# A change to a kernel

A Trainium2 kernel in raw Bass. Each change is traced through the code before it is run; then its result is given, and at the end why.

## The inputs

From the reference program:

~~~python
kernel_name = 'mk_flamingo_gated_d1_seqx_r2_1afa08'
~~~

The reference program's inputs, by name, type and shape:

~~~text
x: float32 [4, 2048, 512]
ctx_1024: float32 [4, 77, 512]
g_xattn: float32 [1]
g_ffn: float32 [1]
L0_xattn_ln_gamma: float32 [512]
L0_xattn_ln_beta: float32 [512]
L0_xattn_w_q: float32 [512, 1024]
L0_xattn_w_kv: float32 [512, 2048]
L0_xattn_w_out: float32 [1024, 512]
L0_xattn_b_out: float32 [512]
L0_xattn_gate: float32 [1]
L0_ffn_gate_w: float32 [10, 512]
L0_ffn_gate_b: float32 [10]
L0_ffn_expert_w: float32 [8, 512, 512]
L0_ffn_expert_b: float32 [8, 512]
~~~

## The kernel

This version passes the check below. Parts that the changes do not touch are left out, as marked.

~~~python
from contextlib import ExitStack
import concourse.bass as bass
from concourse import mybir
from concourse.alu_op_type import AluOpType as ALU
F32 = mybir.dt.float32
F16 = mybir.dt.float16
I32 = mybir.dt.int32
U32 = mybir.dt.uint32
ACT = mybir.ActivationFunctionType
AX_X = mybir.AxisListType.X
P = 128
D = 512
DT = D // P
HEADS = 16
DH = 64
INNER = HEADS * DH
PAIRS = INNER // P
BATCH = 4
SEQ = 2048
KEYS = 77
TOKENS = BATCH * SEQ
TILES = TOKENS // P
TPB = SEQ // P
COLS = HEADS * KEYS
KT = -(-COLS // P)
# ... lines 26 to 28 left out
BANK_HEADS = (6, 5, 5)
HEAD0 = (0, 6, 11)
PT_GROUPS = ((0, 4), (4, 8), (8, 10))
EPS = 1e-5
EXPERTS = 8
GATES = EXPERTS + 2
TOP_K = 2
# ... lines 36 to 39 left out
TABLE_ROWS = TABLE_TILES * P
# ... lines 41 to 53 left out
PRODUCTS = ((0, 0), (0, 1), (1, 0))
REGION = DT * 2 * COLS
# ... lines 56 to 58 left out
def load_u(engine, u_sb, u_dram, b, g):
# ... lines 60 to 62 left out
    yield engine.dma_start(u_sb[:, k0:whole], u[k0 * P:whole * P].rearrange("(k p) l n -> p k l n", p=P))
    if k1 == KT:
        first = (KT - 1) * P
        yield engine.dma_start(u_sb[0:LAST, KT - 1], u[first:COLS, 0:1].broadcast_to([LAST, 2, D]))
        yield engine.dma_start(u_sb[LAST:P, KT - 1, 0], u[first:first + ROOM, 1])
        yield engine.dma_start(u_sb[LAST:LAST_LO, KT - 1, 1], u[first + ROOM:COLS, 1])
class Rows:
    def __init__(self, stack, nc):
        def sb(name, shape, dt=F32):
            return stack.enter_context(nc.sbuf_tensor(name, shape, dt))
        def sem(name):
            return stack.enter_context(nc.semaphore(name))
# ... lines 75 to 84 left out
        self.z_parts = sb("z_parts", [P, 2, 2, D], F16)
        self.zT = sb("zT", [P, 2, 2, DT, P], F16)
        self.gate_parts = sb("gate_parts", [P, DT, 2, GATES], F16)
# ... lines 88 to 95 left out
        self.spread_ready = sem("spread_ready")
        self.rstd_ready = sem("rstd_ready")
        self.z_ready = sem("z_ready")
        self.affine_done = sem("affine_done")
# ... lines 100 to 108 stand in the diff
    MEASURED, NORMALIZED, SPLIT, TURNED, THIRD = 2, 5, 9, 13, 15
    C_SCALE, W16, V_SCALE = 16.0, 64.0, 16.0
    K_SCALE, WQ_SCALE = 2.0, M_SCALE * DH ** -0.5 / 2.0
    KV_CHUNKS, WQ_CHUNKS, WOUT_CHUNKS = 4, 2, 2
    PER_CHUNK = PAIRS // WOUT_CHUNKS
    PAIR_KEYS = 2 * KEYS
    TWOS = PAIRS // 2
    KD = KT // 2
    NU = BATCH * KD
    CK = BATCH * KEYS
    HALVES = (slice(0, DH), slice(DH, P))
    SEQ = [("ctx", n) for n in range(DT // 2)] + [("k", n) for n in range(TWOS)] + [("gates", 0)]
    SEQ += [("wq", n) for n in range(TWOS)]
    SEQ += [("v", n) for n in range(TWOS)] + [("m", n) for n in range(PAIRS)]
    for n in range(NU):
        SEQ += [("u", n)]
        SEQ += [("m", PAIRS + k) for k in range(n * (DT - 1) * PAIRS // NU, (n + 1) * (DT - 1) * PAIRS // NU)]
    AT = {job: n for n, job in enumerate(SEQ)}
    with ExitStack() as stack:
        def sb(name, shape, dt=F32):
            return stack.enter_context(nc.sbuf_tensor(name, shape, dt))
        def sem(name):
            return stack.enter_context(nc.semaphore(name))
        CHUNK = 2 * DT * D
# ... lines 133 to 135 left out
        def as_raw(chunk):
            return chunk.bitcast(F32).rearrange("p (t n) -> p t n", t=DT)
        def as_parts(chunk):
            return chunk.rearrange("p (l t n) -> p l t n", l=2, t=DT)
        k_parts = arena[:, 0:2 * PAIRS * CK].rearrange("p (l m c) -> p l m c", l=2, m=PAIRS)
# ... lines 141 to 144 left out
        ctxT = arena[:, at:at + 2 * DT * CK].rearrange("p (l t c) -> p l t c", l=2, t=DT)
        at = REGION // 2 + CHUNK
        fill = arena[:, at:at + 2 * FILL * 4].bitcast(F32).rearrange("p (r w) -> p r w", w=4)
        ones_row = arena[0:1, at + 2 * FILL * 4:at + 2 * FILL * 4 + KEYS]
        lent = u_sb[:].rearrange("p k l n -> p (k l n)")
        ctx_sb = lent[0:KEYS, 0:2 * BATCH * D].bitcast(F32).rearrange("p (b d) -> p b d", b=BATCH)
        raw_wout = lent[:, 0:2 * PAIRS * D].bitcast(F32).rearrange("p (m n) -> p m n", m=PAIRS)
        at = 2 * PAIRS * D
# ... lines 153 to 155 left out
        wout_parts = sb("wout_parts", [P, PAIRS, 2, D], F16)
        u_stage = sb("u_stage", [P, US, 2, 2, D], F16)
        wq_parts = sb("wq_parts", [P, 2, PAIRS, D], F16)
        bias_parts = sb("bias_parts", [1, 2, D], F16)
        gates, tanhs = row.gates, row.tanhs
        u_gain = sb("u_gain", [P, 1])
        tanh_half = sb("tanh_half", [P, 1])
        banks = [stack.enter_context(nc.psum_tensor(f"fold{i}", [P, 2, 512], F32)) for i in range(NB)]
        ident_in = sem("ident_in")
        ctx_in = sem("ctx_in")
        kv_in = [sem(f"kv_in{i}") for i in range(KV_CHUNKS)]
        wq_in = [sem(f"wq_in{i}") for i in range(WQ_CHUNKS)]
        wout_in = [sem(f"wout_in{i}") for i in range(WOUT_CHUNKS)]
        small_in = sem("small_in")
        gate_rows_in = sem("gate_rows_in")
# ... lines 171 to 182 left out
        hi_ready = sem("hi_ready")
        lo_ready = sem("lo_ready")
# ... lines 185 to 192 left out
        def head_of(to, h):
            return to[:, :, h * KEYS:(h + 1) * KEYS]
        def job(what, n):
            bank = banks[AT[what, n] % NB]
            keys = bank[:, :, 0:CK]
# ... lines 198 to 202 left out
            if what == "gates":
                return [(row.gate_parts[:, :, 0, :], row.gate_parts[:, :, 1, :],
                         bank[:, 0, 0:DT * GATES].rearrange("p (t g) -> p t g", t=DT), G_SCALE)]
            if what == "wq":
                return [(wq_parts[:, 0, two], wq_parts[:, 1, two], bank[:], WQ_SCALE)]
            if what == "v":
                return [(head_of(v_block[half, 0], 4 * n + 2 * k + a), head_of(v_block[half, 1], 4 * n + 2 * k + a),
                         bank[half, k, 0:CK].rearrange("p (b j) -> p b j", b=BATCH), V_SCALE / (C_SCALE * W16))
                        for k in range(2) for a, half in enumerate(HALVES)]
            if what == "m":
                t, m = divmod(n, PAIRS)
                hi, lo = (m_all[:, :, t, part, m * PAIR_KEYS:(m + 1) * PAIR_KEYS].rearrange("p b (a j) -> p a b j", a=2)
# ... lines 215 to 217 left out
            to = u_sb[:, two] if q is None else u_stage[:, q % US]
            return [(to[:, :, 0], to[:, :, 1], bank[:], u_gain[:])]
        def u_pieces(n):
# ... lines 221 to 227 left out
            return [(stage[:, 0], u_sb[:, k]),
                    (stage[0:LAST, 1, 0:1].broadcast_to([LAST, 2, D]), u_sb[0:LAST, k + 1]),
                    (stage[0:ROOM, 1, 1], u_sb[LAST:P, k + 1, 0]),
                    (stage[ROOM:LAST, 1, 1], u_sb[LAST:LAST_LO, k + 1, 1])]
        def u_stores(slot, last):
            return 16 * sum(len(u_pieces(n)) for n in range(NU) if staged(n) in range(slot, last + 1, US))
        row.u_stores = [u_stores(s, NU) for s in range(US)]
        block = stack.enter_context(nc.Block())
        @block.sync
        def _(sp):
            def load_columns(to, src, c, signal):
                sp.dma_start(to, src[:, c * D:(c + 1) * D].rearrange("(t p) n -> p t n", p=P)).then_inc(signal, 16)
            sp.dma_start(ident[:], identity).then_inc(ident_in, 16)
# ... lines 241 to 245 left out
            sp.dma_start(gate_rows[:], gate_w).then_inc(gate_rows_in, 16)
# ... lines 247 to 251 left out
            sp.dma_start(gates[:, 2:3], g_ffn.rearrange("(a b) -> a b", a=1).broadcast_to([P, 1])).then_inc(small_in, 16)
            sp.dma_start(bias[:], b_out.rearrange("(a d) -> a d", a=1)).then_inc(small_in, 16)
            sp.wait_ge(product_ready, AT["ctx", DT // 2 - 1] + 1)
# ... lines 255 to 259 left out
            sp.dma_start(table.rearrange("(p c r) w -> p c (r w)", p=P, c=FILLS),
                         fill.rearrange("p r w -> p (r w)").unsqueeze(1).broadcast_to([P, FILLS, FILL * 4]),
                         ).then_inc(table_clear, 16)
            sp.dma_start(row.gamma[:], ln_gamma.rearrange("(a d) -> a d", a=1).broadcast_to([P, D])).then_inc(
                row.affine_in, 16)
            sp.dma_start(row.beta[:], ln_beta.rearrange("(a d) -> a d", a=1).broadcast_to([P, D])).then_inc(
                row.affine_in, 16)
            for i in range(2):
                sp.dma_start(row.x_ln[:, i, :], x_in[i * P:(i + 1) * P, :]).then_inc(row.x_ln_in[i], 16)
            for n in range(NU):
                if staged(n) is not None:
                    sp.wait_ge(hi_ready, AT["u", n] + 1)
                    sp.wait_ge(lo_ready, AT["u", n] + 1)
                if n == NORMALIZED:
                    for i in range(2):
# ... lines 275 to 284 stand in the diff
            sp.wait_ge(u_stored[0], u_stores(0, 0))
            sp.wait_ge(table_clear, 16)
        @block.tensor
        def _(pe):
            def bank(n):
                if n >= NB:
                    pe.wait_ge(hi_ready, n - NB + 1)
                    pe.wait_ge(lo_ready, n - NB + 1)
                return banks[n % NB]
            def turn_ctx(n, out):
                for t in range(2):
                    for b in range(BATCH):
                        last = pe.transpose(out[:, t, b * KEYS:(b + 1) * KEYS],
                                            ctx_sb[:, b, (2 * n + t) * P:(2 * n + t + 1) * P], ident[0:KEYS, 0:KEYS])
                return last
            def project(m, out):
                c, col = divmod(m * P, D)
                for h in range(2):
                    pe.wait_ge(kvw_hi_ready, 2 * c + h + 1)
                    pe.wait_ge(kvw_lo_ready, 2 * c + h + 1)
                    for k in range(2):
                        for t in range(2 * h, 2 * h + 2):
                            for wp, cp in PRODUCTS:
                                last = pe.matmul(out[:, k, 0:CK], kvw_parts[c][:, wp, t, col + k * P:col + (k + 1) * P],
                                                 ctxT[:, cp, t, :], start=(t == 0 and (wp, cp) == PRODUCTS[0]),
                                                 stop=(t == DT - 1 and (wp, cp) == PRODUCTS[-1]))
                return last
            def turn_gates(out):
                pe.wait_ge(gate_rows_in, 16)
                for t in range(DT):
                    last = pe.transpose(out[:, 0, t * GATES:(t + 1) * GATES], gate_rows[:, t * P:(t + 1) * P],
                                        ident[0:GATES, 0:GATES])
                return last
            def turn_wq(n, out):
                c, col = divmod(2 * n * P, D)
                pe.wait_ge(wq_in[c], 16)
                for k in range(2):
                    for t in range(DT):
                        last = pe.transpose(out[:, k, t * P:(t + 1) * P], raw_wq[c][:, t, col + k * P:col + (k + 1) * P],
                                            ident[:])
                return last
            def multiply_m(n, out):
                t, m = divmod(n, PAIRS)
                for wp, kp in PRODUCTS:
                    for a, half in enumerate(HALVES):
                        last = pe.matmul(out[:, a, 0:CK], wq_parts[half, wp, m, t * P:(t + 1) * P], k_parts[half, kp, m, :],
                                         start=((wp, kp) == PRODUCTS[0]), stop=((wp, kp) == PRODUCTS[-1]))
                return last
            def multiply_u(n, out):
# ... lines 334 to 337 left out
                for k in range(2 * j, 2 * j + 2):
# ... lines 339 to 343 left out
                    for m in range((keys - 1) // PAIR_KEYS, k * P // PAIR_KEYS - 1, -1):
                        mine = P if (m + 1) * PAIR_KEYS >= keys else (m + 1) * PAIR_KEYS - k * P
                        for vp, wp in PRODUCTS:
                            last = pe.matmul(out[0:mine, k - 2 * j, :], v_block[:, vp, b, k * P:k * P + mine],
                                             wout_parts[:, m, wp, :],
                                             start=((vp, wp) == PRODUCTS[0]), stop=((vp, wp) == PRODUCTS[-1]))
                            if k == 0 and (vp, wp) == PRODUCTS[0]:
# ... lines 351 to 356 stand in the diff
                out = bank(at)
                if what == "ctx":
                    last = turn_ctx(n, out)
                elif what == "k":
                    if n == 0:
                        pe.wait_ge(hi_ready, AT["ctx", DT // 2 - 1] + 1)
                        pe.wait_ge(lo_ready, AT["ctx", DT // 2 - 1] + 1)
# ... lines 364 to 368 left out
                elif what == "v":
                    last = project(PAIRS + 2 * n, out)
                elif what == "m":
                    if n < PAIRS:
                        pe.wait_ge(hi_ready, AT["wq", n // 2] + 1)
                        pe.wait_ge(lo_ready, AT["wq", n // 2] + 1)
                    last = multiply_m(n, out)
                else:
                    if n == 0:
                        pe.wait_ge(hi_ready, AT["v", TWOS - 1] + 1)
# ... lines 379 to 384 stand in the diff
        ORDER = [step for job_ in SEQ for step in [job_] + AFTER.get(job_, [])]
        @block.scalar
        def _(act):
            act.wait_ge(row.half_ready, 1)
            act.activation(tanh_half[:], row.minus_half[:], ACT.Tanh)
            for what, n in ORDER:
# ... lines 391 to 395 left out
                if what == "wout":
                    pairs = slice(n * PER_CHUNK, (n + 1) * PER_CHUNK)
                    act.wait_ge(wout_in[n], 16)
                    act.mul(wout_parts[:, pairs, 0, :], raw_wout[:, pairs], W16).then_inc(wout_hi_ready, 1)
# ... lines 400 to 409 left out
                if what == "u":
                    if n == 0:
                        act.wait_ge(gain_ready, 1)
                    if n == SPLIT:
                        for i in range(2):
                            act.wait_ge(row.affine_done, i + 1)
                            act.copy(row.z_parts[:, i, 0, :], row.z[:, i, :]).then_inc(row.z_hi_ready, 1)
# ... lines 417 to 419 left out
                act.wait_ge(product_ready, AT[what, n] + 1)
                for hi, lo, sums, scale in job(what, n):
                    last = act.activation(hi, sums, ACT.Copy, scale=scale)
                last.then_inc(hi_ready, 1)
        @block.vector
        def _(dve):
# ... lines 426 to 435 left out
            dve.memset(ones16[:], 1.0)
            dve.wait_ge(ident_in, 16)
            dve.tensor_copy(ident16[:], ident[:])
            for what, n in ORDER:
# ... lines 440 to 476 left out
                dve.wait_ge(hi_ready, AT[what, n] + 1)
# ... lines 478 to 482 left out
                last.then_inc(lo_ready, 1)
        @block.gpsimd
        def _(pool):
# ... lines 486 to 489 left out
            for c in range(WOUT_CHUNKS):
                pairs = slice(c * PER_CHUNK, (c + 1) * PER_CHUNK)
                pool.wait_ge(wout_hi_ready, c + 1)
                pool.tensor_scalar(raw_wout[:, pairs], raw_wout[:, pairs], W16, None, ALU.mult).then_inc(wout_scaled, 1)
                pool.wait_ge(wout_scaled, c + 1)
                pool.tensor_tensor(wout_parts[:, pairs, 1, :], raw_wout[:, pairs], wout_parts[:, pairs, 0, :],
# ... lines 496 to 500 left out
            for i in range(2):
                pool.wait_ge(row.z_hi_ready, i + 1)
                pool.tensor_tensor(row.z_parts[:, i, 1, :], row.z[:, i, :], row.z_parts[:, i, 0, :],
                                   ALU.subtract).then_inc(row.z_lo_ready, 1)
            pool.wait_ge(row.spread_ready, 3)
            pool.tensor_tensor(row.rstd[:, 0], row.spread[:, 0], row.minus_half[:], ALU.pow).then_inc(row.rstd_ready, 1)
def attend(nc, ident, ident16, x_in, u_dram, m_all, u_sb, comb, gate_b,
           ln, table, placed, ones16, expert_w, w_parts, listing, expert_b, expert_bias, bias_in):
    with ExitStack() as stack:
        def sb(name, shape, dt=F32):
            return stack.enter_context(nc.sbuf_tensor(name, shape, dt))
        def psum(name, shape, dt=F32):
            return stack.enter_context(nc.psum_tensor(name, shape, dt))
        def sem(name):
            return stack.enter_context(nc.semaphore(name))
        w_raw = sb("w_raw", [P, 2, D // 2])
        gamma, beta, x_ln, z, z_parts, zT = ln.gamma, ln.beta, ln.x_ln, ln.z, ln.z_parts, ln.zT
        stats, moments, spread, rstd, minus_half = ln.stats, ln.moments, ln.spread, ln.rstd, ln.minus_half
        gate_parts, ffn_gain = ln.gate_parts, ln.ffn_gain
        x_res = sb("x_res", [P, 2, D])
        top = sb("top", [P, 2, HEADS])
        less = sb("less", [P, 2, HEADS])
        minus_scale = sb("minus_scale", [P, BANK_HEADS[0]])
# ... lines 524 to 534 left out
        yT = sb("yT", [P, 2, 2, DT, P], F16)
# ... lines 536 to 557 left out
        row = sb("row", [P, GROUP * TOP_K])
# ... lines 559 to 561 left out
        tile_whole = sb("tile_whole", [P, GROUP * TOP_K], I32)
        tile_f = sb("tile_f", [P, GROUP * TOP_K])
        part_f = sb("part_f", [P, GROUP * TOP_K])
        kept = sb("kept", [P, GROUP, TOP_K])
# ... lines 566 to 574 stand in the diff
        totals = routing[:, RANK0 + GROUP * TOP_K * EXPERTS:RANK0 + (GROUP + 1) * TOP_K * EXPERTS]
        w_in = [sem(f"w_in{s}") for s in range(2)]
        w_hi_ready = sem("w_hi_ready")
        w_lo_ready = sem("w_lo_ready")
        u_in = [sem(f"u_in{g}") for g in range(len(PT_GROUPS))]
        x_ln_in, zT_in = ln.x_ln_in, ln.zT_in
        stats_ready, moments_ready, spread_ready, rstd_ready = (
            ln.stats_ready, ln.moments_ready, ln.spread_ready, ln.rstd_ready)
        z_ready, affine_done, z_hi_ready, z_lo_ready = ln.z_ready, ln.affine_done, ln.z_hi_ready, ln.z_lo_ready
# ... lines 584 to 590 stand in the diff
        pT_hi_in = [sem(f"pT_hi_in{s}") for s in range(2)]
        pT_lo_in = [sem(f"pT_lo_in{s}") for s in range(2)]
        inverse_ready = sem("inverse_ready")
        p_ready = sem("p_ready")
# ... lines 595 to 627 left out
        def live(i):
            return not isinstance(i, int) or 0 <= i < TILES
        def later(i, n):
            return not isinstance(i, int) or i >= n
        def live_group(g):
            return not isinstance(g, int) or 0 <= g < GROUPS
        def run(engine, step, tail):
            first, last = 3 * GROUP, TILES - GROUP
            for i in range(first):
                step(i, i % 2, i // GROUP, i % GROUP)
            with engine.Fori(0, (last - first) // GROUP) as r:
                for k in range(GROUP):
                    step(GROUP * r + first + k, k % 2, r + first // GROUP, k)
# ... lines 641 to 646 left out
        def side(g):
            return 1 if isinstance(g, int) and g == GROUPS - 2 else 0
        def landed(i, s):
            return 8 * (i - s) + 16
        def w_half(i, s, part):
            at = part * D + s * (D // 2)
            return w_parts[:, bass.ds(i // 2, 1), at:at + D // 2].rearrange("p a n -> p (a n)")
        def rows(tensor, i):
            return tensor[bass.ds(i * P, P), :]
        block = stack.enter_context(nc.Block())
        @block.sync
        def _(sp):
            def load_x_ln(i, s):
                sp.dma_start(x_ln[:, s, :], rows(x_in, i)).then_inc(x_ln_in[s], 16)
            def load_x_res(i, s):
                sp.dma_start(x_res[:, s, :], rows(x_in, i)).then_inc(x_res_in[s], 16)
            def load_w(i, s):
                if later(i, 2):
                    sp.wait_ge(w_lo_ready, i - 1)
                w_rows = expert_w.rearrange("e (t p) (h n) -> (e t) h p n", p=P, h=2)
                sp.dma_start(w_raw[:, s, :], w_rows[bass.ds(i // 2, 1), s].rearrange("a p n -> (a p) n")).then_inc(
                    w_in[s], 16)
            def turn_z(i, s):
                sp.wait_ge(z_hi_ready, i + 1)
                sp.nop(nofuse=True)
                sp.wait_ge(z_lo_ready, i + 1)
                sp.nop(nofuse=True)
                if later(i, 2):
                    sp.wait_ge(scores_ready, 3 * (i - 1))
                    sp.nop(nofuse=True)
                sp.dma_start_transpose(out=zT[:, s].rearrange("p l t q -> p (l t) q"),
                                       in_=z_parts[:, s].rearrange("p l d -> p (l d)")).then_inc(zT_in[s], 16)
# ... lines 679 to 697 left out
                sp.nop(nofuse=True)
                sp.dma_start_transpose(out=pT[:, s, 1], in_=p_parts[:, 1]).then_inc(pT_lo_in[s], 16)
            def store(i, s):
                sp.wait_ge(x_out_ready, i + 1)
# ... lines 702 to 708 stand in the diff
                if live(i - 2):
                    if later(i, 4):
                        sp.wait_ge(x_out_ready, i - 3)
                    load_x_res(i - 2, s)
# ... lines 713 to 724 left out
            def batch(b, first=False, last=False):
                i0 = b * TPB
                step(i0, 0)
                if first:
                    for u_stored, stores in zip(ln.u_stored, ln.u_stores):
# ... lines 730 to 732 left out
                if first:
                    for i in range(2, 6):
                        step(i, i % 2)
                else:
                    for g in range(len(PT_GROUPS)):
                        sp.wait_ge(u_read, 3 * i0 + g - 2)
                        sp.nop(nofuse=True)
                        for load in load_u(sp, u_sb, u_dram, b, g):
                            load.then_inc(u_in[g], 16)
                with sp.Fori(2 if first else 0, TPB // 2 - 3) as q:
# ... lines 743 to 747 left out
            batch(0, first=True)
# ... lines 749 to 754 left out
            sp.dma_start(expert_bias[:], expert_b.rearrange("(a e) d -> a e d", a=1).broadcast_to(
                [P, EXPERTS, D])).then_inc(bias_in, 16)
# ... lines 757 to 759 left out
        def _(pe):
            def score(i, s, banks):
                if 0 in banks:
                    pe.wait_ge(zT_in[s], landed(i, s))
                for k in banks:
                    if later(i, 2):
                        pe.wait_ge(exp_ready, 3 * (i - 2) + k + 1)
                    n, c0 = BANK_HEADS[k] * KEYS, HEAD0[k] * KEYS
                    for t in range(DT):
                        for zp, mp in PRODUCTS:
                            m = m_all[:, bass.ds(i // TPB, 1), t, mp, c0:c0 + n].rearrange("p a c -> p (a c)")
                            last = pe.matmul(scores[s][k][:, 0:n], zT[:, s, zp, t, :], m,
                                             start=(t == 0 and (zp, mp) == PRODUCTS[0]),
                                             stop=(t == DT - 1 and (zp, mp) == PRODUCTS[-1]))
                    last.then_inc(scores_ready, 1)
            def mix_values(i, s):
# ... lines 776 to 778 left out
                for g, (k0, k1) in enumerate(PT_GROUPS):
                    if later(i, TPB):
                        pe.wait_ge(u_in[g], (64 if k1 == KT else 16) * (i // TPB))
                    for k in range(k0, min(k1, KT - 1)):
                        for pp, up in PRODUCTS:
                            last = pe.matmul(mix[:], pT[:, s, pp, k, :], u_sb[:, k, up, :],
                                             start=(k == 0 and (pp, up) == PRODUCTS[0]), stop=False)
                    if k1 == KT:
                        for part, n in ((0, P), (1, LAST_LO)):
                            last = pe.matmul(mix[:], pT[0:n, s, part, KT - 1, :], u_sb[0:n, KT - 1, part, :],
# ... lines 789 to 792 left out
            def turn_last(i, s):
                pe.wait_ge(y_ready, i + 1)
                pe.wait_ge(exp_ready, 3 * TILES)
                for t in range(DT):
                    last = pe.transpose(turned[:, t, :], y[:, s, t * P:(t + 1) * P], ident[:])
                last.then_inc(y_turned, 1)
            def gate(i, s, q, turn):
                if isinstance(i, int) and i == TILES - 1:
# ... lines 801 to 808 left out
                bank = gate_bank[:, turn].rearrange("p l g -> p (l g)")
                for t in range(DT):
                    pe.matmul(bank, yT[:, s, 0, t, :], gate_parts[:, t].rearrange("p l g -> p (l g)"), start=(t == 0),
                              stop=False)
                    last = pe.matmul(bank[:, 0:GATES], yT[:, s, 1, t, :], gate_parts[:, t, 0, :], start=False,
                                     stop=(t == DT - 1))
                last.then_inc(gate_summed, 1)
            def rank(g):
# ... lines 817 to 821 left out
                pe.matmul(rank_bank, ones16[:], placed[:].unsqueeze(1).broadcast_to([P, GROUP, TOP_K * EXPERTS]),
                          start=False, stop=False)
                for t in range(GROUP - 1):
                    last = pe.matmul(rank_bank[:, t + 1:], ones16[:], onehot[:, t:t + 1].broadcast_to(
# ... lines 826 to 837 stand in the diff
                    gate(i - 4, s, q, turn)
            def tail(i, s, turn):
                if live(i - 2):
                    mix_values(i - 2, s)
# ... lines 842 to 848 left out
                if i == TILES + GROUP - 1:
                    rank(GROUPS - 1)
                    pe.wait_ge(placed_ready, GROUPS + 1)
                    pe.matmul(totals, ones16[:], placed[:], start=True, stop=True).then_inc(counted, 1)
            run(pe, step, tail)
        @block.scalar
        def _(act):
            def split_z(i, s):
                act.wait_ge(affine_done, i + 1)
                if later(i, 2):
                    act.wait_ge(zT_in[s], landed(i - 2, s))
                    act.nop(nofuse=True)
                act.copy(z_parts[:, s, 0, :], z[:, s, :]).then_inc(z_hi_ready, 1)
            def exponent(i, s, k):
# ... lines 863 to 865 left out
                for h in range(HEAD0[k], HEAD0[k] + BANK_HEADS[k]):
                    at = (h - HEAD0[k]) * KEYS
                    last = act.activation(expd[:, s, h * KEYS:(h + 1) * KEYS], scores[s][k][:, at:at + KEYS], ACT.Exp,
# ... lines 869 to 890 left out
                act.activation(w_half(i, s, 0), w_raw[:, s, :], ACT.Copy, scale=W_SCALE).then_inc(w_hi_ready, 1)
            def exponent_gap(g):
                act.wait_ge(gap_ready, g + 1)
                act.activation(ratio[:], gap[:], ACT.Exp).then_inc(ratio_ready, 1)
# ... lines 895 to 903 stand in the diff
                if live(i - 3):
                    split_y(i - 3, 1 - s)
                if live(i):
                    exponent(i, s, 2)
# ... lines 908 to 924 left out
            act.wait_ge(bias_in, 16)
            act.mul(expert_bias[:], expert_bias[:], W_SCALE)
        @block.vector
        def _(dve):
# ... lines 929 to 936 left out
            def normalize(i, s):
                if later(i, 2):
                    dve.wait_ge(z_lo_ready, i - 1)
# ... lines 940 to 946 left out
            def less_top(i, s, k):
                h0, nh = HEAD0[k], BANK_HEADS[k]
                bank = scores[s][k][:, 0:nh * KEYS].rearrange("p (h j) -> p h j", h=nh)
                dve.wait_ge(scores_ready, 3 * i + k + 1)
                dve.tensor_reduce(top[:, s, h0:h0 + nh], bank, AX_X, ALU.max).then_inc(top_ready, 1)
# ... lines 952 to 954 left out
            def probabilities(i, s):
# ... lines 956 to 959 left out
                dve.scalar_tensor_tensor(e, e, P_SCALE, inverse[:, s].unsqueeze(2).broadcast_to([P, HEADS, KEYS]),
# ... lines 961 to 1075 left out
            def place_3(g):
                if later(g, 1) and side(g) == 0:
                    dve.wait_ge(listing.scattered[0], 16 * GROUP * TOP_K * (g - side(g - 1)))
# ... lines 1079 to 1101 left out
            def place_6(g):
                after(g, 11)
                dve.tensor_tensor(placed[:], placed[:], hot_sum[:], ALU.add).then_inc(placed_ready, 1)
# ... lines 1105 to 1263 left out
            dve.memset(placed[:], 0.0).then_inc(placed_ready, 1)
# ... lines 1265 to 1268 left out
            listing.find_tiles(dve, 0).then_inc(listing.listed, 1)
        @block.gpsimd
        def _(pool):
# ... lines 1272 to 1274 left out
            def z_low(i, s):
                pool.wait_ge(z_hi_ready, i + 1)
                pool.tensor_tensor(z_parts[:, s, 1, :], z[:, s, :], z_parts[:, s, 0, :], ALU.subtract).then_inc(
# ... lines 1278 to 1338 left out
class Listing:
    def __init__(self, stack, nc):
        def sb(name, shape, dt=F32):
            return stack.enter_context(nc.sbuf_tensor(name, shape, dt))
# ... lines 1343 to 1358 left out
        self.scattered = [stack.enter_context(nc.semaphore(f"scattered{n}")) for n in range(3)]
        self.done = stack.enter_context(nc.semaphore("list_done"))
        self.listed = stack.enter_context(nc.semaphore("listed"))
        self.steps = 0
    def scatter(self, pool, table, side, t, k, signal):
        pool.indirect_dma_start(table, bass.IndirectOffsetOnAxis(
# ... lines 1365 to 1374 left out
        last, n = self.tiles_f, 1
        for to in self.ends:
# ... lines 1377 to 1396 left out
class Choice:
    def __init__(self, stack, nc, k, x_got, sum_got, yT_banks, out_banks):
        def sem(name):
            return stack.enter_context(nc.semaphore(f"{name}_{k}"))
        def sb(name, shape, dt):
            return stack.enter_context(nc.sbuf_tensor(f"{name}_{k}", shape, dt))
# ... lines 1403 to 1406 left out
        self.yT_bank, self.out_bank = yT_banks, out_banks
# ... lines 1408 to 1410 left out
        self.y_hi_ready = sem("y_hi_ready")
        self.y_lo_ready = sem("y_lo_ready")
        self.yT_summed = sem("yT_summed")
        self.expert_summed = sem("expert_summed")
        self.biased_ready = sem("biased_ready")
        self.result_ready = sem("result_ready")
        self.put = [sem(f"put{s}") for s in range(RING)]
def run_experts(nc, ident, ones16, w_parts, slots, expert_bias, bias_in, got_rings, comb, x_final, table, listing):
    R = RING
    EARLY = 4
    LEAD = 4
    TURNS = 3
    with ExitStack() as stack:
        def sb(name, shape, dt=F32):
            return stack.enter_context(nc.sbuf_tensor(name, shape, dt))
        y = sb("expert_y", [P, TURNS, D], F32)
        biased = sb("biased", [P, TURNS, D], F32)
        result = sb("result", [P, R, D], F32)
        yT = sb("expert_yT", [P, TURNS, 2, DT, P], F16)
        w_of = w_parts.rearrange("p (e t) x -> p e t x", t=DT)
        yT_banks = [stack.enter_context(nc.psum_tensor(f"yT_bank{s}", [P, DT, P], F32)) for s in range(TURNS)]
        out_banks = [stack.enter_context(nc.psum_tensor(f"out_bank{s}", [P, D], F32)) for s in range(TURNS)]
        one_ring, two_ring = got_rings
        choices = [Choice(stack, nc, 0, one_ring, one_ring, yT_banks, out_banks),
                   Choice(stack, nc, 1, two_ring[:, :, 0], two_ring[:, :, 1], yT_banks, out_banks)]
        early_x = sb("early_x", [P, EARLY, 1], I32)
        early_sum = sb("early_sum", [P, EARLY, 1], I32)
        early_ready = stack.enter_context(nc.semaphore("early_ready"))
        early_sum_in = [stack.enter_context(nc.semaphore(f"early_sum_in{s}")) for s in range(EARLY)]
        halves = comb.rearrange("n (l d) -> (n l) d", l=2)
        tile_expert, inner_passes = listing.tile_expert, listing.inner_passes
        cleared = stack.enter_context(nc.semaphore("cleared"))
        spare_bank = stack.enter_context(nc.psum_tensor("spare_bank", [P, D], F32))
        warmed = stack.enter_context(nc.semaphore("warmed"))
        WARM = 14
        entry_in = [stack.enter_context(nc.semaphore(f"entry_in{n}")) for n in range(2)]
        FIRST = 2
        def entries(k, r):
            if k == 0:
                return entry_in[0], 16 * (FIRST + R * r)
# ... lines 1451 to 1454 left out
        def later(j, n):
            return not isinstance(j, int) or j >= n
        def first_pass(r):
            return isinstance(r, int) and r == 0
        def buffer(s):
            return s % R % TURNS
# ... lines 1461 to 1481 left out
        block = stack.enter_context(nc.Block())
        @block.sync
        def _(sp):
            spots = table.rearrange("(p t) w -> p t w", p=P)
            def fetch(k, r, places, signals):
                for s, (place, signal) in enumerate(zip(places, signals)):
                    sp.dma_start(slots[:, k, r * R + s, :],
                                 spots[:, bass.ds(place, 1), :].rearrange("p a w -> p (a w)")).then_inc(signal, 16)
            def places(k, r):
                row = listing.tile_at[0:1, k, r * R:(r + 1) * R]
                return nc.values_load_multi_w_load_instructions(row, (sp.engine,), min_val=0, max_val=TABLE_TILES - 1,
                                                                skip_runtime_bounds_check_because="find_tiles clamps it")[1]
            sp.wait_ge(listing.listed, 1)
            first = places(0, 0)
            sp.wait_ge(listing.scattered[0], 16 * TOP_K * (TILES - 2 * GROUP))
            sp.wait_ge(listing.scattered[1], 16 * 2 * GROUP)
            fetch(0, 0, first, FIRST * entry_in[0:1] + (R - FIRST) * entry_in[1:2])
            for r in range(1, PASSES):
                sp.wait_ge(entry_in[0], 16 * (FIRST + R * (r - 1)))
                fetch(0, r, places(0, r), R * entry_in[0:1])
                if r == 1:
                    sp.wait_ge(listing.listed, 2)
                    sp.wait_ge(listing.scattered[2], 16 * 2 * GROUP)
# ... lines 1505 to 1511 left out
        def _(pool):
            def gather(signal, to, source, rows):
                pool.indirect_dma_start(to, None, source, bass.IndirectOffsetOnAxis(ap=rows, axis=0),
                                        bounds_check=source.shape[0] - 1, oob_is_err=False).then_inc(signal, 16)
# ... lines 1516 to 1541 left out
            for c in choices:
                def step(r, s, live, _):
                    if live(LEAD) and not (c.k == 0 and first_pass(r) and s + LEAD < LEAD):
                        _, place, j = at(r, s, LEAD)
                        gathers(c, place, j)
                    if live(-1):
                        _, place, j = at(r, s, -1)
# ... lines 1549 to 1558 left out
        def _(pe):
# ... lines 1560 to 1584 left out
            for c in choices:
# ... lines 1586 to 1590 left out
                if c.k == 1:
                    pe.wait_ge(listing.listed, 2)
                tiles = run(pe, c, step, 1, uses_experts=True)
        @block.scalar
        def _(act):
            def high_y(c, j, s):
# ... lines 1597 to 1599 left out
                act.copy(yT[:, s, 0], c.yT_bank[s][:]).then_inc(c.y_hi_ready, 1)
# ... lines 1601 to 1608 left out
            def clear(ring, n):
                act.activation(ring, ones16[:, 0:1].broadcast_to([P, n]), ACT.Copy, scale=0.0).then_inc(cleared, 1)
# ... lines 1611 to 1625 left out
        def _(dve):
# ... lines 1627 to 1638 left out
            def low_y(c, j, s):
# ... lines 1640 to 1642 left out
                dve.tensor_tensor(yT[:, s, 1], c.yT_bank[s][:], yT[:, s, 0], ALU.subtract).then_inc(c.y_lo_ready, 1)
            def weigh_bias(c, r, s, j, e):
# ... lines 1645 to 1650 left out
                dve.scalar_tensor_tensor(biased[:, buffer(s), :],
                                         expert_bias[:, bass.ds(e, 1), :].rearrange("p a n -> p (a n)"), own[:, 1:2],
                                         c.sum_got[:, s, :], ALU.mult, ALU.add).then_inc(c.biased_ready, 1)
            def name_out(c, r, s, j, first_tiles):
# ... lines 1655 to 1660 left out
                own = slots[:, c.k, bass.ds(j, 1), 0:1].rearrange("p a b -> p (a b)")
# ... lines 1662 to 1666 left out
            def finish(c, r, s, j):
                own = slots[:, c.k, bass.ds(j, 1), 1:2].rearrange("p a b -> p (a b)")
# ... lines 1669 to 1671 left out
                dve.scalar_tensor_tensor(result[:, s, :], c.out_bank[buffer(s)][:], own, biased[:, buffer(s), :],
# ... lines 1673 to 1677 left out
            listing.find_tiles(dve, 1).then_inc(listing.listed, 1)
# ... lines 1679 to 1700 left out
def flamingo_block(nc, x, ctx_1024, g_xattn, g_ffn, L0_xattn_ln_gamma, L0_xattn_ln_beta, L0_xattn_w_q,
                   L0_xattn_w_kv, L0_xattn_w_out, L0_xattn_b_out, L0_xattn_gate, L0_ffn_gate_w, L0_ffn_gate_b,
                   L0_ffn_expert_w, L0_ffn_expert_b, identity, out):
    x_in = x.rearrange("b s d -> (b s) d")
    x_final = out.rearrange("b s d -> (b s) d")
    u_dram = nc.dram_tensor("u_dram", [BATCH, COLS, 2, D], F16, kind="Internal").ap()
    comb = nc.dram_tensor("comb", [TOKENS, 2 * D], F32, kind="Internal").ap()
    table = nc.dram_tensor("table", [TABLE_ROWS, 4], F32, kind="Internal").ap()
    with ExitStack() as stack:
        ident = stack.enter_context(nc.sbuf_tensor("ident", [P, P], F32))
        ident16 = stack.enter_context(nc.sbuf_tensor("ident16", [P, P], F16))
        ones16 = stack.enter_context(nc.sbuf_tensor("ones16", [P, P], F16))
        placed = stack.enter_context(nc.sbuf_tensor("placed", [P, TOP_K * EXPERTS], F16))
        arena = stack.enter_context(nc.sbuf_tensor("arena", [P, REGIONS * REGION], F16))
        m_all = arena[:, REGION:].rearrange("p (b t l c) -> p b t l c", b=BATCH, t=DT, l=2)
        w_parts = arena[:, 0:EXPERTS * DT * W_STEP].rearrange("p (e x) -> p e x", x=W_STEP)
        u_sb = stack.enter_context(nc.sbuf_tensor("u_sb", [P, KT, 2, D], F16))
        row = Rows(stack, nc)
        fold_context(nc, ident, identity, ident16, ones16, L0_xattn_w_q, L0_xattn_w_kv, L0_xattn_w_out, L0_xattn_b_out, L0_xattn_gate,
                     g_xattn, ctx_1024, arena, m_all, u_dram, u_sb, table,
                     x_in, L0_xattn_ln_gamma, L0_xattn_ln_beta, L0_ffn_gate_w, g_ffn, row)
        listing = Listing(stack, nc)
        bias_in = stack.enter_context(nc.semaphore("bias_in"))
        expert_bias = u_sb[:].rearrange("p k l n -> p (k l n)")[:, 0:2 * EXPERTS * D].bitcast(F32).rearrange(
            "p (e n) -> p e n", e=EXPERTS)
        attend(nc, ident, ident16, x_in, u_dram, m_all, u_sb, comb,
               L0_ffn_gate_b, row, table, placed, ones16, L0_ffn_expert_w, w_parts, listing, L0_ffn_expert_b, expert_bias,
               bias_in)
        slots = stack.enter_context(nc.sbuf_tensor("slots", [P, TOP_K, LIST, 4], F32))
        got_rings = [stack.enter_context(nc.sbuf_tensor("one_ring", [P, RING, D], F32)),
                     stack.enter_context(nc.sbuf_tensor("two_ring", [P, RING, 2, D], F32))]
        run_experts(nc, ident, ones16, w_parts, slots, expert_bias, bias_in, got_rings, comb, x_final, table, listing)
_INS = ['x', 'ctx_1024', 'g_xattn', 'g_ffn', 'L0_xattn_ln_gamma', 'L0_xattn_ln_beta', 'L0_xattn_w_q',
        'L0_xattn_w_kv', 'L0_xattn_w_out', 'L0_xattn_b_out', 'L0_xattn_gate', 'L0_ffn_gate_w', 'L0_ffn_gate_b',
        'L0_ffn_expert_w', 'L0_ffn_expert_b']
def kernel(**inputs):
    import numpy as _np
    import concourse.bacc as _bacc
    from concourse import mybir as _mybir
# ... lines 1740 to 1744 left out
    for name, a in given:
        arrays[f"in_{name}_dram"] = a
        args.append(nc.dram_tensor(f"in_{name}_dram", a.shape, _mybir.dt.from_np(a.dtype), kind="ExternalInput").ap())
# ... lines 1748 to 1751 left out
~~~

## The check

Each version is built for the chip and then run in the instruction-level simulator with its race detector on. The run must end, and the outputs must be finite and agree with the reference within bounds. A version can fail by a data race, a semaphore race, a deadlock, NaN or inf, wrong values, a read of memory that it has not written, or a refusal by the build. The simulator fills memory that was never written with NaN and refuses most reads of bytes that still belong to an earlier tile.

## Change 1, to the kernel above

~~~diff
--- before.py
+++ after.py
@@ -100,9 +100,11 @@
         self.z_hi_ready = sem("z_hi_ready")
         self.z_lo_ready = sem("z_lo_ready")
         self.zT_in = [sem(f"zT_in{s}") for s in range(2)]
+        self.scores_ready = sem("scores_ready")
 def fold_context(nc, ident, identity, ident16, ones16, wq, wkv, wout, b_out, gate, g_xattn, ctx, arena, m_all, u_dram,
                  u_sb, table, x_in, ln_gamma, ln_beta, gate_w, g_ffn, row):
     NB = 4
+    SCORE_PAIR = 3
     US = FOLD_SLOTS
     FILL = 66
     FILLS = TABLE_TILES // FILL
@@ -275,10 +277,12 @@
                         sp.wait_ge(row.z_ready, i + 1)
                         sp.dma_start(row.x_ln[:, i, :], x_in[(i + 2) * P:(i + 3) * P, :]).then_inc(row.x_ln_in[i], 16)
                 if n == TURNED:
-                    sp.wait_ge(row.z_hi_ready, 1)
-                    sp.wait_ge(row.z_lo_ready, 1)
-                    sp.dma_start_transpose(out=row.zT[:, 0].rearrange("p l t q -> p (l t) q"),
-                                           in_=row.z_parts[:, 0].rearrange("p l d -> p (l d)")).then_inc(row.zT_in[0], 16)
+                    for i in range(2):
+                        sp.wait_ge(row.z_hi_ready, i + 1)
+                        sp.wait_ge(row.z_lo_ready, i + 1)
+                        sp.dma_start_transpose(out=row.zT[:, i].rearrange("p l t q -> p (l t) q"),
+                                               in_=row.z_parts[:, i].rearrange("p l d -> p (l d)")).then_inc(
+                                                   row.zT_in[i], 16)
                 if staged(n) is not None:
                     for piece, to in u_pieces(n):
                         sp.dma_start(to, piece).then_inc(u_stored[staged(n) % US], 16)
@@ -351,6 +355,18 @@
                                 for part in range(2):
                                     pe.matmul(out[0:KEYS, 0, :], ones_row, bias_parts[:, part], start=False, stop=False)
                 return last
+            def first_scores(k):
+                pair = -(-(HEAD0[k] + BANK_HEADS[k]) // 2)
+                need = max(AT["m", (DT - 1) * PAIRS + pair - 1] + 1, len(SEQ) - (len(SEQ) - 1 - SCORE_PAIR) % NB)
+                pe.wait_ge(hi_ready, need)
+                pe.wait_ge(lo_ready, need)
+                n, c0 = BANK_HEADS[k] * KEYS, HEAD0[k] * KEYS
+                for t in range(DT):
+                    for zp, mp in PRODUCTS:
+                        last = pe.matmul(banks[SCORE_PAIR][:, k, 0:n], row.zT[:, 0, zp, t, :], m_all[:, 0, t, mp, c0:c0 + n],
+                                         start=(t == 0 and (zp, mp) == PRODUCTS[0]),
+                                         stop=(t == DT - 1 and (zp, mp) == PRODUCTS[-1]))
+                last.then_inc(row.scores_ready, 1)
             pe.wait_ge(ident_in, 16)
             pe.wait_ge(ctx_in, 16)
             for at, (what, n) in enumerate(SEQ):
@@ -379,6 +395,9 @@
                         pe.wait_ge(lo_ready, AT["v", TWOS - 1] + 1)
                     last = multiply_u(n, out)
                 last.then_inc(product_ready, 1)
+            pe.wait_ge(row.zT_in[0], 16)
+            for k in range(2):
+                first_scores(k)
         AFTER = {("ctx", DT // 2 - 1): [("kvw", 0), ("kvw", 1), ("kvw", 2), ("kvw", 3)], ("k", 2): [("kvw", 4), ("kvw", 5)],
                  ("wq", 1): [("kvw", 6), ("kvw", 7)], ("wq", 3): [("wout", 0)], ("v", 0): [("gains", 0)],
                  ("v", 1): [("wout", 1)]}
@@ -566,9 +585,10 @@
         kept_sum = sb("kept_sum", [P, GROUP])
         kept_div = sb("kept_div", [P, GROUP])
         kept_inv = sb("kept_inv", [P, GROUP])
-        scores = [[psum(f"scores{s}_{k}", [P, 512]) for k in range(3)] for s in range(2)]
+        scores = [[None, None, psum("scores0_2", [P, 512])], [psum(f"scores1_{k}", [P, 512]) for k in range(3)]]
         mix = psum("mix", [P, D])
         routing = psum("routing", [P, 512])
+        scores[0][0:2] = [psum(f"scores0_{k}", [P, 512]) for k in range(2)]
         gate_bank = routing[:, 0:RANK0].rearrange("p (t l g) -> p t l g", t=GROUP, l=2)
         turned = scores[0][0][:].rearrange("p (t q) -> p t q", t=DT)
         rank_bank = routing[:, RANK0:RANK0 + GROUP * TOP_K * EXPERTS].rearrange("p (t e) -> p t e", t=GROUP)
@@ -584,7 +604,7 @@
         x_res_in = [sem(f"x_res_in{s}") for s in range(2)]
         stored = [sem(f"stored{s}") for s in range(2)]
         const_ready = sem("const_ready")
-        scores_ready = sem("scores_ready")
+        scores_ready = ln.scores_ready
         top_ready = sem("top_ready")
         less_ready = sem("less_ready")
         exp_ready = sem("exp_ready")
@@ -702,7 +722,7 @@
                 sp.dma_start(rows(comb, i).rearrange("q (l d) -> q l d", l=2),
                              x_out[:, s, :].unsqueeze(1).broadcast_to([P, 2, D])).then_inc(stored[s], 16)
             def step(i, s):
-                if live(i + 1):
+                if live(i + 1) and not (isinstance(i, int) and i == 0):
                     turn_z(i + 1, 1 - s)
                 if live(i - 4) and not (isinstance(i, int) and i - 4 == TILES - 1):
                     turn_y(i - 4, s)
@@ -826,12 +846,13 @@
                         [P, GROUP - 1 - t, TOP_K * EXPERTS]), start=False, stop=(t == GROUP - 2))
                 last.then_inc(rank_summed, 1)
             def step(i, s, q, turn):
-                if live(i):
+                first = isinstance(i, int) and i == 0
+                if live(i) and not first:
                     score(i, s, (0,))
                 if turn == 2 and live_group(q - 2):
                     rank(q - 2)
                 if live(i):
-                    score(i, s, (1, 2))
+                    score(i, s, (2,) if first else (1, 2))
                 if live(i - 2):
                     mix_values(i - 2, s)
                 if live(i - 4):
@@ -895,9 +916,12 @@
             def step(i, s, q, turn):
                 if live(i - 1):
                     split_p(i - 1, 1 - s)
+                first = isinstance(i, int) and i == 0
+                if first:
+                    split_z(i + 2, s)
                 if live(i):
                     exponent(i, s, 0)
-                if live(i + 2):
+                if live(i + 2) and not first:
                     split_z(i + 2, s)
                 if live(i):
                     exponent(i, s, 1)
~~~

### Trace

1. The hunks, in order.
- H1: `scores_ready` becomes a `Rows` semaphore.
- H2: `SCORE_PAIR = 3` names PSUM tensor `fold3`.
- H3: at `n == TURNED` the sync queue transposes both `z_parts[:, i]` into `zT[:, i]`, signalling `zT_in[i]`.
- H4: new `first_scores(k)` writes `banks[3][:, k, 0:n]` from `row.zT[:, 0]` and `m_all[:, 0]`, and increments `row.scores_ready`.
- H5: after the SEQ loop, PE waits `zT_in[0] >= 16` and runs k = 0, 1.
- H6: `scores0_0` and `scores0_1` are allocated last in `attend`.
- H7: `attend` uses `ln.scores_ready`.
- H8: sync `step(0)` drops `turn_z(1, 1)`.
- H9: PE `step(0)` scores bank 2 only.
- H10: ScalarE `step(0)` runs `split_z(2, 0)` before `exponent(0, 0, 0)`.

2. The sequence in numbers. DT = 4, PAIRS = 8, TWOS = 4, COLS = 1232, KT = 10, KD = 5, NU = 20. Positions 0-1 are ctx, 2-5 k, 6 gates, 7-10 wq, 11-14 v, 15-22 m0-m7. Then come 20 u jobs and 24 m jobs, so len(SEQ) = 67. For u_n the m offsets are range(n*24//20, (n+1)*24//20), and AT[u_n] = 23 + n + n*24//20. u17 = 60, m28 = 61; u18 = 62, m29 = 63; u19 = 64, m30 = 65, m31 = 66. u16 = 58 with m27 = 59. u15 = 56 with m26 = 57.

3. Is `fold3` free when `first_scores` writes it? The last position with `AT % 4 == 3` is 63 (m29). The second term of `need` is 67 - (66 - 3) % 4 = 67 - 3 = 64, which means jobs 0..63 are drained on both `hi_ready` and `lo_ready`. Jobs 64, 65, 66 use fold0, fold1, fold2, so their drains by ScalarE and VectorE touch other banks. The write-after-read on `fold3` is closed by the two waits at 64.

4. Are the m columns written? k = 0: pair = 3, AT[m26] + 1 = 58, need = 64. Columns 0:462 are pairs 0-2 (PAIR_KEYS = 154); for t = 3 these are m24-m26, all before position 63. k = 1: HEAD0 + BANK_HEADS = 11, pair = 6, AT[m29] + 1 = 64. Columns 462:847 lie in pairs 3-5 (462:924), whose last job is m29 at 63. need = 64 covers it exactly. Outputs of 462 and 385 fp32 columns each fit one bank, and each half `[:, k]` is its own bank with `start` on its first matmul. Operands are F16 from SBUF, as in `score`.

5. The transposes of H3. The Trainium skill, DMA: Bandwidth & Descriptors, says transposes corrupt each other only across different streams; both are issued from SP. Can the waits `z_hi_ready >= 2` and `z_lo_ready >= 2` be met? ScalarE copies i = 0, 1 at `n == SPLIT` (9), and GpSimd follows with `z_lo_ready` for both i. TURNED is 13, and neither producer waits on anything sync issues after 13 in the printed lines. PE reads `zT[:, 0]` after `zT_in[0] >= 16`. The counts stay: `landed(1, 1)` = 16, met by the fold transpose that replaces `turn_z(1, 1)`; `landed(3, 1)` = 32 is met by `turn_z(3)`.

6. Semaphore counts of `scores_ready`. Fold gives 2, `score(0, 0, (2,))` gives 3, tile 1 gives 4-6. `less_top` waits `3 * i + k + 1`: 1, 2, 3 for tile 0, 193 - 1 = 192 for tile 63, k = 2, all from PE matmuls, which complete in program order. `turn_z(2, 0)` waits `scores_ready >= 3`, so `zT[:, 0]` is not overwritten before bank 2 has read it. H9 skips the `zT_in` wait because `0 in banks` is false, but the same engine waited on `zT_in[0]` in H5. The counts hold.

7. H10. `split_z(2, 0)` waits `affine_done >= 3` and `zT_in[0] >= landed(0, 0)` = 16 before overwriting `z_parts[:, 0]`. Tile 2's normalisation starts in fold (`spread_ready >= 3`, THIRD = 15). The VectorE step that orders `normalize` against `less_top` is in left-out lines. `less_top(0, 0, 0)` waits only on `scores_ready` in its printed part, not on ScalarE, so no printed cycle arises from the move. Later, `split_z(3, 1)` waits `zT_in[1] >= landed(1, 1)` = 16, which guards the in-flight fold transpose of `z_parts[:, 1]`.

8. Who writes the bytes of `scores[0][0]` and `scores[0][1]` before their first read? Fold allocates four `[P, 2, 512]` fp32 tensors, two banks each, eight banks in all; in allocation order `fold3` is banks 6-7. Its `ExitStack` closes on return. In `attend` the order is scores0_2, scores1_0..2, mix, routing (six banks), then scores0_0 and scores0_1, so in allocation order they fall on banks 6 and 7. The addresses therefore match, and the Trainium skill, PSUM, says that data persists in a bank until overwritten. On addresses alone the values would be right.

9. The names do not match. The write is `pe.matmul(banks[SCORE_PAIR][:, k, 0:n], ...)`, under tensor `fold3`. The first access to the new tensor `scores0_0` is in `less_top(0, 0, 0)`: `dve.tensor_reduce(top[:, s, h0:h0 + nh], bank, AX_X, ALU.max)` with `bank = scores[0][0][:, 0:462]`, after `scores_ready >= 1`, already met by fold. With H9, `score(0, 0, (0,))` and bank 1 are skipped, so no instruction writes `scores0_0` or `scores0_1` before this read. The next writer is `score(2, 0, ...)`, which waits `exp_ready` of tile 0 and so comes after the read. The bytes read last belonged to `fold3`, a released tensor. The check states that the simulator refuses most reads of bytes that still belong to an earlier tile, and nothing marks this reduce as an exception. Had the addresses not matched, the read would still hit bytes never written under the new name. In the passing version every `scores` bank was written by `score` under its own name first; other data carried across blocks, such as `zT`, `m_all` and `u_sb`, lives in tensors allocated in the outer stack.

10. Remaining places. PSUM use in `attend` stays at eight banks. `turned` aliases `scores0_0` and is written only after `exp_ready >= 3 * TILES`, unchanged.

11. Weighing. The waits in steps 3-7 close the races and the counts, and no build rule appears broken. The fault of step 9 is met on every schedule, at the first VectorE reduce of tile 0 in `attend`. A possible deadlock through unseen lines in step 7 ranks below it. The forecast is a refused read of `scores0_0`, whose bytes still belong to `fold3`.

Verdict before the run: it reads memory that it has not written, or goes out of bounds (chance of passing: 10 in 100).

### Result

The version read memory that it had not written, or went out of bounds.

~~~text
RuntimeError: Attempt to read data for psum tensor scores0_0 (id: 11) accessed memory that's potentially conflicting with
  - fold3 (line 165, 
~~~

## Why change 1 failed

Another version passed the same check. Against the failing version (the hunks that bear on the fault; 3 others are left out):

~~~diff
--- before.py
+++ after.py
@@ -102,7 +102,7 @@
         self.zT_in = [sem(f"zT_in{s}") for s in range(2)]
         self.scores_ready = sem("scores_ready")
 def fold_context(nc, ident, identity, ident16, ones16, wq, wkv, wout, b_out, gate, g_xattn, ctx, arena, m_all, u_dram,
-                 u_sb, table, x_in, ln_gamma, ln_beta, gate_w, g_ffn, row):
+                 u_sb, table, x_in, ln_gamma, ln_beta, gate_w, g_ffn, row, pairs):
     NB = 4
     SCORE_PAIR = 3
     US = FOLD_SLOTS
@@ -162,7 +162,7 @@
         gates, tanhs = row.gates, row.tanhs
         u_gain = sb("u_gain", [P, 1])
         tanh_half = sb("tanh_half", [P, 1])
-        banks = [stack.enter_context(nc.psum_tensor(f"fold{i}", [P, 2, 512], F32)) for i in range(NB)]
+        banks = pairs
         ident_in = sem("ident_in")
         ctx_in = sem("ctx_in")
         kv_in = [sem(f"kv_in{i}") for i in range(KV_CHUNKS)]
@@ -524,12 +524,10 @@
             pool.wait_ge(row.spread_ready, 3)
             pool.tensor_tensor(row.rstd[:, 0], row.spread[:, 0], row.minus_half[:], ALU.pow).then_inc(row.rstd_ready, 1)
 def attend(nc, ident, ident16, x_in, u_dram, m_all, u_sb, comb, gate_b,
-           ln, table, placed, ones16, expert_w, w_parts, listing, expert_b, expert_bias, bias_in):
+           ln, table, placed, ones16, expert_w, w_parts, listing, expert_b, expert_bias, bias_in, banks):
     with ExitStack() as stack:
         def sb(name, shape, dt=F32):
             return stack.enter_context(nc.sbuf_tensor(name, shape, dt))
-        def psum(name, shape, dt=F32):
-            return stack.enter_context(nc.psum_tensor(name, shape, dt))
         def sem(name):
             return stack.enter_context(nc.semaphore(name))
         w_raw = sb("w_raw", [P, 2, D // 2])
@@ -585,10 +583,8 @@
         kept_sum = sb("kept_sum", [P, GROUP])
         kept_div = sb("kept_div", [P, GROUP])
         kept_inv = sb("kept_inv", [P, GROUP])
-        scores = [[None, None, psum("scores0_2", [P, 512])], [psum(f"scores1_{k}", [P, 512]) for k in range(3)]]
-        mix = psum("mix", [P, D])
-        routing = psum("routing", [P, 512])
-        scores[0][0:2] = [psum(f"scores0_{k}", [P, 512]) for k in range(2)]
+        scores = [[banks[6], banks[7], banks[0]], banks[1:4]]
+        mix, routing = banks[4:6]
         gate_bank = routing[:, 0:RANK0].rearrange("p (t l g) -> p t l g", t=GROUP, l=2)
         turned = scores[0][0][:].rearrange("p (t q) -> p t q", t=DT)
         rank_bank = routing[:, RANK0:RANK0 + GROUP * TOP_K * EXPERTS].rearrange("p (t e) -> p t e", t=GROUP)
@@ -1740,20 +1736,22 @@
         w_parts = arena[:, 0:EXPERTS * DT * W_STEP].rearrange("p (e x) -> p e x", x=W_STEP)
         u_sb = stack.enter_context(nc.sbuf_tensor("u_sb", [P, KT, 2, D], F16))
         row = Rows(stack, nc)
+        pairs = [stack.enter_context(nc.psum_tensor(f"banks{n}", [P, 2, 512], F32)) for n in range(4)]
+        banks = [pair[:, n, :] for pair in pairs for n in range(2)]
         fold_context(nc, ident, identity, ident16, ones16, L0_xattn_w_q, L0_xattn_w_kv, L0_xattn_w_out, L0_xattn_b_out, L0_xattn_gate,
                      g_xattn, ctx_1024, arena, m_all, u_dram, u_sb, table,
-                     x_in, L0_xattn_ln_gamma, L0_xattn_ln_beta, L0_ffn_gate_w, g_ffn, row)
+                     x_in, L0_xattn_ln_gamma, L0_xattn_ln_beta, L0_ffn_gate_w, g_ffn, row, pairs)
         listing = Listing(stack, nc)
         bias_in = stack.enter_context(nc.semaphore("bias_in"))
         expert_bias = u_sb[:].rearrange("p k l n -> p (k l n)")[:, 0:2 * EXPERTS * D].bitcast(F32).rearrange(
             "p (e n) -> p e n", e=EXPERTS)
         attend(nc, ident, ident16, x_in, u_dram, m_all, u_sb, comb,
                L0_ffn_gate_b, row, table, placed, ones16, L0_ffn_expert_w, w_parts, listing, L0_ffn_expert_b, expert_bias,
-               bias_in)
+               bias_in, banks)
         slots = stack.enter_context(nc.sbuf_tensor("slots", [P, TOP_K, LIST, 4], F32))
         got_rings = [stack.enter_context(nc.sbuf_tensor("one_ring", [P, RING, D], F32)),
                      stack.enter_context(nc.sbuf_tensor("two_ring", [P, RING, 2, D], F32))]
-        run_experts(nc, ident, ones16, w_parts, slots, expert_bias, bias_in, got_rings, comb, x_final, table, listing)
+        run_experts(nc, ident, ones16, w_parts, slots, expert_bias, bias_in, got_rings, comb, x_final, table, listing, banks)
 _INS = ['x', 'ctx_1024', 'g_xattn', 'g_ffn', 'L0_xattn_ln_gamma', 'L0_xattn_ln_beta', 'L0_xattn_w_q',
         'L0_xattn_w_kv', 'L0_xattn_w_out', 'L0_xattn_b_out', 'L0_xattn_gate', 'L0_ffn_gate_w', 'L0_ffn_gate_b',
         'L0_ffn_expert_w', 'L0_ffn_expert_b']
~~~

`first_scores` writes tile 0's scores into `banks[SCORE_PAIR][:, k, 0:n]`, under the tensor `fold3`, which is released when `fold_context` leaves its `ExitStack`. `attend` then allocates `scores0_0` over those bytes; the message names this pair. In the passing kernel `score(i, s, (0,))` wrote `scores0_0` before every read. The change skips that call for tile 0 (`if live(i) and not first`). The message, as far as it is printed, names no instruction; by the code the first read is `dve.tensor_reduce(top[:, s, h0:h0 + nh], bank, AX_X, ALU.max)` in `less_top(0, 0, 0)`, released by `scores_ready >= 1`, which the fold already gave. The deciding rule is the check's, confirmed by the message: most reads of bytes that still belong to an earlier tensor are refused, this one among them.

The repair allocates `pairs` once in `flamingo_block`, sets `banks = pairs` in the fold, and gives `attend` `scores = [[banks[6], banks[7], banks[0]], banks[1:4]]`. `banks[6]` and `banks[7]` are the halves of `pairs[3]`, so writer and reader use one live tensor. This cures the fault, and the hand-over no longer depends on where the allocator places a new tensor either.

The Trainium skill, PSUM, says bank data persists until overwritten, so a chip would read right values if both addresses coincide. The message shows overlap for `scores0_0` only; the chip case is not run.

The trace in hindsight. Step 9 decided it: the write stands under `fold3`, the read under `scores0_0`, and no write to the new name comes between. Step 8 assumed banks are handed out in allocation order; the message confirms the overlap of `scores0_0` with `fold3` and says nothing of `scores0_1`. Step 7 rested on left-out VectorE lines, and steps 5 and 9 partly on unprinted waits (the `z_lo_ready` producers' earlier work, the left-out lines of `exponent` that would order `exp_ready` after the read; the wait and the reduce of `less_top` are printed). No printed hunk of the passing version touches the moved `split_z(i + 2, s)`, the two fold transposes or the waits at 64; unless one of the three left-out hunks does, the deadlock doubt of step 7 did not come true in that simulator run.

To carry over. When a change moves a matmul into an earlier block so that a later block reads its PSUM result, check that writer and reader name the same tensor and that it is allocated in a scope spanning both blocks; most reads of a new tensor on the same bank before the first write to it are refused by the check.
